# A change to a kernel

A Trainium2 kernel in raw Bass. Each change is traced through the code before it is run; then its result is given, and at the end why.

## The inputs

The reference program's inputs, by name, type and shape:

~~~text
L0_attn_a_X: float32 [4, 512, 128]
L0_attn_a_W_Q: float32 [128, 128]
L0_attn_a_W_K: float32 [128, 128]
L0_attn_a_W_V: float32 [128, 128]
L0_attn_b_time_maa_x: float32 [128]
L0_attn_b_time_maa: float32 [4, 1, 1, 128]
L0_attn_b_maa_w1: float32 [128, 128]
L0_attn_b_maa_w2: float32 [4, 32, 128]
L0_attn_b_decay_w1: float32 [64, 128]
L0_attn_b_decay_w2: float32 [64, 128]
L0_attn_b_aaa_w1: float32 [16, 128]
L0_attn_b_aaa_w2: float32 [16, 128]
L0_attn_b_kkk_w1: float32 [16, 128]
L0_attn_b_kkk_w2: float32 [16, 128]
L0_attn_b_gate_w1: float32 [128, 128]
L0_attn_b_gate_w2: float32 [128, 128]
L0_attn_b_ma_w1: float32 [16, 128]
L0_attn_b_ma_w2: float32 [16, 128]
L0_attn_b_mk_w1: float32 [16, 128]
L0_attn_b_mk_w2: float32 [16, 128]
L0_attn_b_time_decay: float32 [128]
L0_attn_b_time_faaaa: float32 [128]
L0_attn_b_time_aaaaa: float32 [128]
L0_attn_b_time_misc_a: float32 [128]
L0_attn_b_time_misc_k: float32 [128]
L0_attn_b_Wr: float32 [128, 128]
L0_attn_b_Wk: float32 [128, 128]
L0_attn_b_Wv: float32 [128, 128]
L0_attn_b_Wo: float32 [128, 128]
L0_attn_b_ln_w: float32 [128]
L0_attn_b_ln_b: float32 [128]
L0_ffn_Wqkv: float32 [6, 128, 3072]
L0_ffn_q_scale: float32 [6, 64]
L0_ffn_k_scale: float32 [6, 64]
L0_ffn_Wo: float32 [6, 1024, 128]
L0_ffn_ln_g: float32 [6, 128]
L0_ffn_ln_b: float32 [6, 128]
L0_ffn_W1: float32 [6, 128, 682]
L0_ffn_b1: float32 [6, 682]
L0_ffn_W2: float32 [6, 341, 128]
L0_ffn_b2: float32 [6, 128]
~~~

## The kernel

This version passes the check below. Parts that the changes do not touch are left out, as marked.

~~~python
from collections import namedtuple
from contextlib import ExitStack
import numpy as np
import concourse.bass as bass
from concourse import mybir
F32 = mybir.dt.float32
I32 = mybir.dt.int32
ALU = mybir.AluOpType
ACT = mybir.ActivationFunctionType
AX = mybir.AxisListType
P = 128
DIM = 128
BATCH, SEQ = 4, 512
EPS = 1e-5
LOWEST = -3.0e38
DEPTH, HEADS, HD, WINDOW = 6, 16, 64, 32
# ... lines 17 to 19 left out
TILES = DEPTH * BATCH * SEQ // P
# ... lines 21 to 24 left out
def retention(nc, shared, ins, x_dram, tables, scales):
    x, ident = shared["x"], shared["ident"]
    with ExitStack() as ctx:
# ... lines 28 to 155 left out
        def _(act):
# ... lines 157 to 169 left out
            for n in range(RET_TILES + 1):
# ... lines 171 to 176 left out
                if n < RET_TILES:
# ... lines 178 to 180 left out
                    act.activation(e[:, n % 2, :], banks[3 + n % 2][:, :], ACT.Exp, bias=neg_max[:, n:n + 1],
# ... lines 182 to 187 left out
        def _(dve):
# ... lines 189 to 211 left out
            def stack_tables(first):
                for n in range(first, min(first + ROT_EACH, 4 * DEPTH)):
                    layer, kind = n // 4, n % 4
                    s = qk_scale[:, kind // 2, layer, :].rearrange("p (f d) -> p f d", f=2)
                    if kind % 2:
                        s = s[:, ::-1, :]
                    dve.tensor_tensor(shared["rot"][:, layer, :, kind, :].rearrange("p t (f d) -> p t f d", f=2),
                                      base[:, :, kind, :].rearrange("p t (f d) -> p t f d", f=2),
                                      s.unsqueeze(1).broadcast_to([P, 4, 2, HD // 2]), ALU.mult)
            def output(n):
                dve.wait_ge(pe_o, n + 1)
                dve.tensor_tensor(x[:, n, :], banks[7][:, 0:DIM], x[:, n, :], ALU.add).then_inc(x_set, 1)
# ... lines 224 to 262 left out
        def _(pool):
            def inverse_std(b):
# ... lines 265 to 267 left out
                pool.tensor_scalar(rstd[:, rows], meanvar[:, rows, 1], EPS, 1.0, ALU.add, ALU.mult).then_inc(var_set, 1)
                pool.wait_ge(var_set, b + 1)
                pool.tensor_tensor(rstd[:, rows], rstd[:, rows], mhalf[:, :], ALU.pow).then_inc(rstd_set, 1)
            def join(b, i, to):
# ... lines 272 to 274 left out
                pool.tensor_tensor(to[:, b % 2, :], turned[:, i, :], turned[:, i + 1, :], ALU.add).then_inc(joined, 1)
# ... lines 276 to 285 left out
GROUPS = TILES // 4
NAMES = (
# ... lines 288 to 290 left out
    "pe_center", "center_sq", "center_set", "pe_var", "std_read", "std_set", "xn_set", "xg_set",
    "pe_gate0", "pe_gate1", "pe_gate2", "pe_lin0", "pe_lin1", "pe_lin2", "gelu0", "gelu1", "gelu2",
    "hid0", "hid1", "hid2", "pe_down", "x_set",
) + tuple(f"{kind}_{c}" for kind in ("proj", "rotated", "squared", "summed", "roped", "united", "turned", "kept")
# ... lines 295 to 298 left out
HALVED = {
    ("gate", 1), ("gate", 2), ("k0", 1), ("k0", 2), ("k0", 3), ("k1", 0),
    ("k1", 1), ("lin", 0), ("lin", 1), ("q0", 1), ("q0", 3), ("q1", 0),
# ... lines 302 to 304 left out
Group = namedtuple("Group", ("number", "layer", "row", "pair", "half"))
def ffn_stack(nc, shared, w):
    xo, ident, rot, mask = shared["x"], shared["ident"], shared["rot"], shared["mask"]
    with ExitStack() as ctx:
# ... lines 309 to 316 left out
        vec = sb("vec", [P, 2, 9])
        center_m = sb("center_m", [P, P])
        mean_m = sb("mean_m", [P, P])
        eps = sb("eps", [P, 1])
# ... lines 321 to 348 left out
        std = sb("std", [P, SEQ])
        hid = sb("hid", [P, 3, SEQ])
        work = [ps(f"work{n}") for n in range(4)]
        bank_s = [ps("bank_s0"), ps("bank_s1")]
        bank_o = ctx.enter_context(nc.psum_tensor(shared["tag"] + "bank_o", [P, 2, 512], F32))
        done, passed = shared["done"], shared["passed"]
# ... lines 355 to 358 left out
        tile0, group0, layer0 = run * TILES, run * GROUPS, run * DEPTH
        x0 = run * (GROUPS + BATCH) + BATCH
# ... lines 361 to 367 left out
        def is_slot(n, which):
            return isinstance(n, int) and n == which
        BANK = {
# ... lines 371 to 382 left out
            "wa2": 3,
            "ct": 1,
            "w2": 3,
            "p_v0": (2, 2, 3, 3),
            "va": 1,
            "wg2": 1,
# ... lines 389 to 394 stand in the diff
                return
            eng.wait_ge(done[name], tile + (tile0 + 1))
        def wait_group(eng, name, group):
            group = group.number if isinstance(group, Group) else group
            if isinstance(group, int) and not 0 <= group < GROUPS:
                return
            eng.wait_ge(done[name], group + (group0 + 1))
        def wait_x(eng, group):
            if isinstance(group, int) and not -BATCH <= group < GROUPS:
                return
            eng.wait_ge(done["x_set"], group + (x0 + 1))
        def apart(eng, n):
            if not isinstance(n, int):
                eng.sem_inc(passed, 1)
        def live(tile):
            return not isinstance(tile, int) or 0 <= tile < TILES
# ... lines 411 to 416 stand in the diff
                    def of(lag, k=n // 4):
                        return Group(group + (k - lag), layer + (k - lag) // 4, (k - lag) % 4, (k - lag) % 2,
                                     (odd + (k - lag) // 4) % 2)
                    def at(lag, n=n):
                        return tile + (n - lag), (n - lag) % 4, of(0, (n - lag) // 4)
                    body(tile + n, n % 4, group + n // 4, at, of)
# ... lines 423 to 425 left out
        def _(sp):
# ... lines 427 to 432 left out
            def load_mlp(layer):
                half = layer % 2
                sp.dma_start(w_1[:, half, :, :], w["w1"][layer]).then_inc(mlp_in, 16)
                sp.dma_start(w_2[:, half, :, :], w["w2"][layer]).then_inc(mlp_in, 16)
                sp.dma_start(vec[:, half, :], w["vec"][layer]).then_inc(mlp_in, 16)
            def spread_values(layer, n):
# ... lines 439 to 444 left out
                if not (isinstance(tile, int) and tile < 2):
# ... lines 446 to 453 left out
            def spread_probs(layer, n):
# ... lines 455 to 460 left out
                if not (isinstance(tile, int) and tile < 2):
# ... lines 462 to 519 left out
        def _(pe):
            def spans(pieces):
                return [slice(SEQ // pieces * k, SEQ // pieces * (k + 1)) for k in range(pieces)]
            def project(t, T, g, c):
                if not live(t):
                    return
                if c == FIRST_IN and T == 0:
                    wait_x(pe, g.number - BATCH)
# ... lines 528 to 531 left out
                bank = work[(BANK["p_" + c][T] + g.row) % 4]
                pieces = 4 if 6 * t + PARTS[c] < QUARTERED[run] else 2 if (c, T) in HALVED else 1
                for s in spans(pieces):
                    col = 512 * PARTS[c] + s.start
                    last = pe.matmul(bank[:, s], xst[:, g.row, P * T:P * (T + 1)],
                                     w_qkv[:, g.half, col:col + 512 // pieces], start=True, stop=True)
                last.then_inc(done["proj_" + c], 1)
            def turn(t, T, g, c):
# ... lines 540 to 542 left out
                bank = work[(BANK["t_" + c][T] + g.row) % 4]
                for n in range(4):
                    last = pe.transpose(bank[:, P * n:P * (n + 1)], roped[:, CHUNKS.index(c), T % 2, P * n:P * (n + 1)],
# ... lines 546 to 563 left out
            def weigh(t, T, g, j):
                if not live(t):
                    return
                if j == 0:
                    pe.wait_ge(v_in[T % 2], (2 * g.number + (tile0 // 2 + T // 2 + 1)) * 32)
                    apart(pe, t)
                    pe.wait_ge(p_in[T % 2], (2 * g.number + (tile0 // 2 + T // 2 + 1)) * 128)
# ... lines 571 to 584 left out
            def project_out(t, T, g):
# ... lines 586 to 590 left out
                bank = work[(BANK["wo"][T] + g.row) % 4]
                for n in range(PAIRS):
                    last = pe.matmul(bank[:, 0:P], w_o[:, g.half, n, :], o_t[:, T % 2, n, :], start=n == 0, stop=n == PAIRS - 1)
                last.then_inc(done["pe_wo"], 1)
            def center(g):
                if not live_group(g):
                    return
                wait(pe, "mid_set", 4 * g.number + 3)
                bank = work[(BANK["ct"] + g.row) % 4]
                for s in spans(2 if ("center", 0) in HALVED else 1):
                    last = pe.matmul(bank[:, s], center_m[:, :], mshift[:, g.pair, s], start=True, stop=True)
                last.then_inc(done["pe_center"], 1)
            def variance(g):
                if not live_group(g):
                    return
                wait_group(pe, "center_sq", g)
                bank = work[(BANK["va"] + g.row) % 4]
                for s in spans(2 if ("variance", 0) in HALVED else 1):
                    last = pe.matmul(bank[:, s], mean_m[:, :], c_sq[:, s], start=True, stop=True)
                last.then_inc(done["pe_var"], 1)
            def up(g, kind, k):
                if not live_group(g):
# ... lines 613 to 626 stand in the diff
                    last = pe.matmul(bank[:, :], w_2[0:n, g.half, k, :], hid[0:n, k, :], start=k == 0, stop=k == 2)
                last.then_inc(done["pe_down"], 1)
            def turn_in(s):
                pe.wait_ge(xn_nat, 16 * run + 4 * s + 4)
                for n in range(4):
                    last = pe.transpose(work[s][:, P * n:P * (n + 1)],
                                        natural(s)[:, P * n:P * (n + 1)], ident[:, :])
                last.then_inc(x_turned, 1)
            def turn_back(s):
                if s == BATCH - 1:
                    wait_x(pe, GROUPS - 1)
# ... lines 638 to 644 left out
            def slot(N, T, G, at, of):
                if T == 0:
# ... lines 647 to 649 left out
                    up(of(4), "lin", 0)
                    wait_group(pe, "gelu1", G - 4)
                    project(*at(4), "q0")
                    wait(pe, "kept_k0", N - 6)
                    up(of(4), "lin", 1)
                    wait(pe, "ot_set", N - 10)
                    weigh(*at(9), 0)
# ... lines 657 to 667 stand in the diff
                    scores(*at(6), 0)
                    scores(*at(6), 1)
                    wait(pe, "kept_k1", N - 6)
                    project(*at(4), "q1")
                    wait(pe, "kept_q1", N - 6)
                    project_out(*at(10))
# ... lines 674 to 679 left out
                elif T == 1:
# ... lines 681 to 696 left out
                    up(of(4), "lin", 2)
                    if is_slot(N, TILES + 13):
# ... lines 699 to 701 left out
                    project(*at(4), "k1")
                    wait(pe, "kept_k1", N - 6)
                    project(*at(4), "q1")
                    wait(pe, "masked0", N - 7)
                    wait(pe, "masked1", N - 7)
                    scores(*at(6), 0)
# ... lines 708 to 714 stand in the diff
                    project(*at(4), "k0")
                    wait(pe, "squared_q1", N - 5)
# ... lines 717 to 722 stand in the diff
                    weigh(*at(9), 0)
                    weigh(*at(9), 1)
                    wait(pe, "squared_k0", N - 4)
                    turn(*at(6), "q0")
                    wait(pe, "squared_q0", N - 4)
# ... lines 728 to 734 stand in the diff
                    wait(pe, "masked0", N - 7)
                    wait(pe, "masked1", N - 7)
                    scores(*at(6), 0)
                    scores(*at(6), 1)
# ... lines 739 to 745 stand in the diff
                    turn(*at(5), "k0")
                    wait(pe, "v_out0", N - 6)
                    project(*at(5), "v0")
                    wait_group(pe, "std_read", G - 3)
                    turn(*at(5), "q0")
# ... lines 751 to 754 left out
                elif T == 3:
# ... lines 756 to 773 left out
                    up(of(3), "gate", 2)
                    wait(pe, "kept_q1", N - 6)
                    project(*at(4), "q1")
                    wait(pe, "v_out1", N - 7)
                    up(of(3), "gate", 0)
                    wait(pe, "squared_k1", N - 4)
                    project_out(*at(10))
# ... lines 781 to 786 stand in the diff
            pe.wait_ge(consts_set, N_CONSTS * (run + 1))
            for s in range(BATCH):
                turn_in(s)
            wait_x(pe, -1)
            slots(pe, slot)
            turn_back(BATCH - 1)
        @block.scalar
        def _(act):
            def square(t, T, g, c):
# ... lines 796 to 801 left out
                act.activation(sq[:, i % 2, :], work[(BANK["p_" + c][T] + g.row) % 4][:, :], ACT.Square
                               ).then_inc(done["squared_" + c], 1)
            def guess(t, T, g):
# ... lines 805 to 808 left out
                act.activation(y_n[:, :], ssq[:, T % 2, :, :].rearrange("p c h -> p (c h)"), ACT.Ln,
                               scale=float(2 ** RSQRT_SHIFT)).then_inc(done["log_set"], 1)
                wait(act, "log_set", t)
                act.activation(y_n[:, :], y_n[:, :], ACT.Exp, bias=shift_back[:, :], scale=-0.5
                               ).then_inc(done["guessed"], 1)
            def keep(t, T, g, c):
# ... lines 815 to 818 left out
                src = work[(BANK["t_" + c][T] + g.row) % 4][:, :].rearrange("p (g n) -> p g n", g=4)
# ... lines 820 to 826 left out
            def values_out(t, T, g, gp):
# ... lines 828 to 831 left out
                if live(t - 3):
                    act.wait_ge(v_in[(T - 3) % 2], (2 * g.number + (tile0 // 2 + (T - 3) // 2 + 1)) * 32)
                act.copy(v_nat[:, T, gp, :, :],
                         work[(BANK[f"p_v{gp}"][T] + g.row) % 4][:, :].rearrange("p (h d) -> p h d", d=HD)
# ... lines 836 to 858 left out
            def center_square(g):
                if not live_group(g):
                    return
                wait_group(act, "pe_center", g)
                wait_group(act, "pe_var", g.number - 1)
                act.activation(c_sq[:, :], work[(BANK["ct"] + g.row) % 4][:, :], ACT.Square).then_inc(done["center_sq"], 1)
            def center_out(g):
# ... lines 866 to 868 left out
                for k in range(3):
                    wait_group(act, f"pe_gate{k}", g.number - 1)
                    wait_group(act, f"pe_lin{k}", g.number - 1)
                act.copy(x_c[:, :], work[(BANK["ct"] + g.row) % 4][:, :]).then_inc(done["center_set"], 1)
            def log_var(g):
                if not live_group(g):
                    return
                wait_group(act, "pe_var", g)
                wait_group(act, "xn_set", g.number - 1)
                act.activation(std[:, :], work[(BANK["va"] + g.row) % 4][:, :], ACT.Ln, bias=eps[:, :]).then_inc(done["std_read"], 1)
            def inv_std(g):
                if not live_group(g):
                    return
                wait_group(act, "std_read", g)
                act.activation(std[:, :], std[:, :], ACT.Exp, scale=-0.5).then_inc(done["std_set"], 1)
                if isinstance(g.number, int) and g.number == GROUPS - 1:
                    act.preload_act_table_set(GELU_TABLE)
            def gain_bias(g):
                if not live_group(g):
# ... lines 888 to 890 left out
                act.activation(x_c[:, :], x_c[:, :], ACT.Identity, bias=vec[:, g.half, 1:2], scale=vec[:, g.half, 0:1]
                               ).then_inc(done["xg_set"], 1)
            def gelu(g, k):
# ... lines 894 to 897 left out
                wait_group(act, "pe_down", g.number - 1)
                act.activation(hid[0:n, k, :], work[(BANK[f"wg{k}"] + g.row) % 4][0:n, :], ACT.Gelu, bias=vec[0:n, g.half, 2 + k:3 + k]
                               ).then_inc(done[f"gelu{k}"], 1)
            def enter(s):
                act.wait_ge(x_turned, BATCH * run + s + 1)
                act.copy(xst[0:64, s, 0:SEQ], work[s][0:64, :])
                act.copy(xst[64:P, s, 1:SEQ + 1], work[s][64:P, :]).then_inc(done["x_set"], 1)
            def slot(N, T, G, at, of):
# ... lines 906 to 922 left out
                elif T == 1:
# ... lines 924 to 929 left out
                    values_again(*at(7))
                    values_out(*at(6), 1)
                    square(*at(4), "k1")
                    exponent(*at(7), 0)
                    square(*at(4), "q1")
                    keep(*at(5), "q1")
# ... lines 936 to 945 stand in the diff
                    values_again(*at(7))
                    keep(*at(6), "k1")
                    exponent(*at(7), 0)
                    square(*at(4), "q1")
                    exponent(*at(7), 1)
                    square(*at(4), "k1")
                    values_out(*at(6), 0)
                    log_var(of(3))
                    keep(*at(5), "k0")
                    inv_std(of(3))
# ... lines 956 to 961 left out
                    gain_bias(of(3))
                    exponent(*at(6), 1)
                elif T == 3:
# ... lines 965 to 971 left out
                    gelu(of(3), 2)
                    square(*at(4), "q1")
                    gelu(of(3), 0)
                    keep(*at(5), "q0")
                    gelu(of(3), 1)
                    if live_group(G - 3) and not is_slot(G - 3, GROUPS - 1):
# ... lines 978 to 985 left out
        def _(dve):
            def rotate(t, T, g, c):
# ... lines 988 to 993 left out
                kind = 0 if c[0] == "q" else 2
                src = work[(BANK["p_" + c][T] + g.row) % 4][:, :]
                table = rot[:, g.layer, T, :, :]
                cosine = table[:, kind, :].unsqueeze(1).broadcast_to([P, 8, HD])
                sine = table[:, kind + 1, :].rearrange("p (f d) -> p f d", f=2).unsqueeze(1).broadcast_to([P, 8, 2, HD // 2])
# ... lines 999 to 1003 left out
            def sum_squares(t, T, g, c):
# ... lines 1005 to 1008 left out
                dve.tensor_reduce(ssq[:, T % 2, i, :], sq[:, i % 2, :].rearrange("p (h d) -> p h d", h=8),
                                  AX.X, ALU.add).then_inc(done["summed_" + c], 1)
            def norms(t, T, g, step):
# ... lines 1012 to 1027 left out
                else:
                    wait(dve, "norm2", t)
                    wait(dve, "united_k1", t - 2)
                    dve.scalar_tensor_tensor(rnorm[:, T % 2, :, :].rearrange("p c h -> p (c h)"), u, 1.5, y,
                                             ALU.add, ALU.mult).then_inc(done["unit_set"], 1)
            def mask_max(t, T, g, j):
# ... lines 1034 to 1039 left out
                for hp in range(PAIRS):
                    last = dve.tensor_tensor_reduce(s_m[:, T % 2, j, hp, :], bank_s[j][:, 64 * hp:64 * hp + 64],
                                                    mask[:, first:first + 2 * WINDOW], 1.0, LOWEST, ALU.add, ALU.max,
                                                    smax[:, T % 2, j, hp:hp + 1])
                last.then_inc(done[f"masked{j}"], 1)
            def sum_probs(t, T, g, j):
# ... lines 1046 to 1049 left out
                dve.tensor_reduce(psum_p[:, j, :], s_m[:, T % 2, j, :, :], AX.X, ALU.add
# ... lines 1051 to 1057 left out
            def turn_probs(t, T, g, j):
# ... lines 1059 to 1061 left out
                if live(t - 1):
                    dve.wait_ge(p_in[(T - 1) % 2], (2 * g.number + (tile0 // 2 + (T - 1) // 2 + 1)) * 128)
                dve.transpose(p_turned[:, :, j, :, :].rearrange("p f h q -> p h f q"), s_m[:, T % 2, j, :, :]
                              ).then_inc(done[f"turned_p{j}"], 1)
            def mid(t, T, g):
# ... lines 1067 to 1069 left out
                if T == 0:
                    wait_x(dve, g.number - 2)
                bank = work[(BANK["wo"][T] + g.row) % 4]
                for rows, first in ((slice(0, 64), P * T), (slice(64, P), P * T + 1)):
                    last = dve.tensor_tensor(mshift[rows, g.pair, first:first + P], bank[rows, 0:P],
                                             xst[rows, g.row, first:first + P], ALU.add)
                last.then_inc(done["mid_set"], 1)
            def mid_norm(g):
                if not live_group(g):
                    return
                wait_group(dve, "std_set", g)
                wait_group(dve, "center_set", g)
                dve.tensor_tensor(x_c[:, :], x_c[:, :], std[:, :], ALU.mult).then_inc(done["xn_set"], 1)
            def hidden(g, k):
                if not live_group(g):
                    return
                n = min(P, HID - P * k)
# ... lines 1087 to 1099 stand in the diff
                        to = natural(BATCH - 1)[rows, :]
                    last = dve.scalar_tensor_tensor(to, bank[rows, :], vec[rows, g.half, 8:9],
                                                    mshift[rows, g.pair, first:first + SEQ], ALU.add, ALU.add)
                last.then_inc(done["x_set"], 1)
            def normed(first, last):
                dve.wait_ge(x_rstd, 2 * run + (1 if first == 0 else 2))
# ... lines 1106 to 1112 left out
            def add_to_outer(s):
                dve.wait_ge(pe_back, BATCH * run + s + 1)
                rows = xo[:, 4 * s:4 * s + 4, :]
                dve.tensor_tensor(rows, early[s][:, :].rearrange("p (t d) -> p t d", t=4), rows, ALU.add
                                  ).then_inc(x_added, 1)
            def slot(N, T, G, at, of):
                if T == 0:
                    rotate(*at(4), "k0")
                    norms(*at(5), 0)
                    hidden(of(4), 0)
                    rotate(*at(4), "q0")
                    turn_probs(*at(8), 1)
                    hidden(of(4), 1)
# ... lines 1126 to 1145 left out
                elif T == 1:
# ... lines 1147 to 1156 left out
                    hidden(of(4), 2)
                    if is_slot(N, TILES + 13):
# ... lines 1159 to 1165 left out
                elif T == 2:
                    rotate(*at(4), "k0")
                    norms(*at(5), 0)
                    invert(*at(8), 0)
                    rotate(*at(4), "q0")
                    mask_max(*at(7), 0)
# ... lines 1172 to 1177 stand in the diff
                        for s in range(BATCH - 1):
                            turn_round(s)
                    mask_max(*at(7), 1)
                    norms(*at(5), 2)
                    sum_squares(*at(4), "q0")
                    norms(*at(5), 3)
# ... lines 1184 to 1188 left out
                    mask_max(*at(6), 0)
                    sum_probs(*at(7), 1)
                    mid(*at(10))
                    sum_squares(*at(4), "k1")
                    sum_squares(*at(4), "q1")
                    invert(*at(7), 1)
# ... lines 1195 to 1201 stand in the diff
                    sum_squares(*at(4), "q0")
                    turn_probs(*at(8), 0)
                    norms(*at(5), 2)
                    sum_probs(*at(7), 1)
                    norms(*at(5), 3)
                    sum_squares(*at(4), "k0")
# ... lines 1208 to 1232 left out
        def _(pool):
            def rope(t, T, g, c):
# ... lines 1235 to 1239 left out
                pool.tensor_tensor(roped[:, i, T % 2, :], rot_c[:, i % 2, :], rot_s[:, i % 2, :], ALU.add
# ... lines 1241 to 1264 left out
            def inverse_std(n, first, last):
                pool.wait_ge(x_stats, 32 * run + 16 + last)
                cols = slice(first, last)
                pool.tensor_scalar(rstd[:, cols], meanvar[:, cols, 1], EPS, 1.0, ALU.add, ALU.mult).then_inc(x_var, 1)
                pool.wait_ge(x_var, 3 * run + 1 + n)
                pool.tensor_tensor(rstd[:, cols], rstd[:, cols], mhalf[:, cols], ALU.pow).then_inc(x_rstd, 1)
            def slot(N, T, G, at, of):
# ... lines 1272 to 1324 left out
            pool.memset(eps[:, :], EPS).then_inc(consts_set, 1)
# ... lines 1326 to 1332 left out
MATS = ("maa1", "maa2", "r", "k", "v", "o", "gate1", "gate2", "wa1", "wa2", "k1", "k2", "ones", "mean")
VECS = ("maa_x", "maa0", "maa1", "maa2", "maa3", "decay", "faaaa", "aaaaa", "misc_a", "misc_k", "ln_w", "ln_b")
# ... lines 1335 to 1342 left out
    for engine, names in order.items():
# ... lines 1344 to 1354 left out
def mixer(nc, shared, ins):
    with ExitStack() as ctx:
# ... lines 1357 to 1369 left out
        vec = {n: vecs[:, i:i + 1] for i, n in enumerate(VECS)}
        vec["pick"] = vecs[:, len(VECS):len(VECS) + HS]
        mixer_inputs(nc, shared, ins, mats, vecs, mat, vec, kept)
        mixer_scan(nc, shared, ins, mat, vec, kept)
# ... lines 1374 to 1385 left out
RINGED = [n for kind, b in PE_IN for n in {"early": [(f, b) for f in EARLY], "late": [(f, b) for f in LATE],
                                           "seconds": [(f, b) for f in SECONDS], "ss": [("ss", b)]}.get(kind, [])]
READ_BY = {"gate1": "gate_t", "wa1": "low_wa", "k1": "low_k", "r": "r_out", "k": "k0", "v": "v_out", "g": "g_out",
           "decay": "z_neg", "a": "a", "ma": "ma", "mk": "mk", "kkk": "kk0", "ss": "ss"}
def in_order():
    pe, dve, pool = [], [("consts",)], [(n, b) for b in ALL_B for n in ("var", "rstd")]
    for kind, b in PE_IN:
        pe += {"turn": [("turn", b)], "lo": [("lo", b)], "log_a": [("pe_log", b, 0), ("pe_log", b, 1)],
               "log_b": [("pe_log", b, 2), ("pe_log", b, 3)], "ss": [("pe_ss", b)],
               "early": [("pe_" + f, b) for f in EARLY], "late": [("pe_" + f, b) for f in LATE],
               "seconds": [("pe_" + f, b) for f in SECONDS]}[kind]
# ... lines 1397 to 1404 left out
    for kind, b in DVE_IN:
        dve += {"xm": [("xm_part", b, g) for g in range(4)], "outs": [("k0", b), ("v_out", b)],
                "keys": [("kk0", b)], "shares": [("k_part", b)],
                "cum": [("cum", b)],
                "ss": [("ss", b)]}[kind]
    dve += [("w_first",)] + [(n, b) for n in ("w", "w_mk", "half_step", "inv_norm", "kk", "b", "k_out", "rk", "kk_out",
                                              "b_scaled", "r_scaled", "k_scaled") for b in ALL_B] + [("last_w",)]
    for kind, b in POOL_IN:
        pool += [("xm", b, g) for g in range(4)] if kind == "xm" else [("kept_share", b)]
    return {"pe": pe, "act": act, "dve": dve, "pool": pool}
def mixer_inputs(nc, shared, ins, mats, vecs, mat, vec, kept):
    x, ident = shared["x"], shared["ident"]
    with ExitStack() as ctx:
# ... lines 1418 to 1430 left out
        half = sb("half", [P, 1])
# ... lines 1432 to 1453 left out
        done, need = counted(ctx, nc, "mixin", in_order())
# ... lines 1455 to 1462 left out
        def _(pe):
# ... lines 1464 to 1489 left out
            def product(name, b, m, rhs, rows=every):
# ... lines 1491 to 1495 left out
                else:
                    before, of = RINGED[n - 6]
                    need(pe, (READ_BY[before], of))
# ... lines 1499 to 1511 left out
            def seconds(b):
# ... lines 1513 to 1515 left out
                product("decay", b, "wa2", low_wa[0:64, :], slice(0, 64))
                product("a", b, "wa2", low_wa[64:96, :], slice(64, 96))
                product("ma", b, "wa2", low_wa[96:128, :], slice(96, 128))
# ... lines 1519 to 1561 left out
        def _(act):
# ... lines 1563 to 1578 left out
            for b in ALL_B:
# ... lines 1580 to 1592 left out
                done(act.activation(z_sig[:, b, :], ringed("decay", b)[:, :], ACT.Sigmoid, bias=vec["decay"]), "z_sig", b)
                done(act.activation(z_neg[:, b, :], ringed("decay", b)[:, :], ACT.Relu, bias=negs[:, 0:1], scale=-1.0),
                     "z_neg", b)
                need(act, ("pe_a", b))
                done(act.activation(a[:, b, :], ringed("a", b)[:, :], ACT.Sigmoid, bias=negs[:, 2:3], scale=-1.0), "a", b)
                need(act, ("pe_ma", b))
                done(act.activation(ma[:, b, :], ringed("ma", b)[:, :], ACT.Sigmoid, bias=negs[:, 3:4], scale=-1.0),
                     "ma", b)
                need(act, ("pe_mk", b))
                done(act.activation(mk[:, b, :], ringed("mk", b)[:, :], ACT.Sigmoid, bias=vec["misc_k"]), "mk", b)
                need(act, ("z_sig", b))
                done(act.activation(z_abs[:, b, :], z_sig[:, b, :], ACT.Abs, bias=mhalf[:, 0:1]), "abs", b)
# ... lines 1605 to 1608 left out
            for b in ALL_B:
                need(act, ("abs", b))
                done(act.activation(z_abs[:, b, :], z_abs[:, b, :], ACT.Ln, bias=half[:, :]), "ln_sig", b)
            act.preload_act_table_set(TABLE)
            for b in ALL_B:
                need(act, ("ss", b))
                done(act.activation(guess[:, b, :], ss[:, b, :], ACT.Ln), "ln_ss", b)
# ... lines 1616 to 1635 left out
        def _(dve):
# ... lines 1637 to 1649 left out
            def mixed(b):
# ... lines 1651 to 1656 left out
                done(dve.scalar_tensor_tensor(mix[:, b % 2, :], xx[:, b, :], vec["maa_x"], xt, ALU.mult, ALU.add),
                     "mix", b)
            def xm_part(b):
                if b > 1:
                    need(dve, ("pe_v", b - 2))
                for g in range(4):
                    need(dve, ("pe_log", b, g))
                    done(dve.scalar_tensor_tensor(xm_of(b, g), banks[g % 2][:, :], vec[f"maa{g}"], xx[:, b, :],
                                                  ALU.add, ALU.mult), "xm_part", b, g)
# ... lines 1666 to 1671 left out
            def keys(b):
                need(dve, ("pe_kkk", b), ("k0", b))
                done(dve.tensor_tensor(kk0[:, b, :], ringed("kkk", b)[:, :], k0[:, b, :], ALU.add), "kk0", b)
# ... lines 1675 to 1678 left out
            def cumulate(b):
                need(dve, ("z_sig", b))
                done(dve.tensor_tensor_scan(cum[:, b, :], gate[:, :, :].rearrange("p c t -> p (c t)"), z_sig[:, b, :],
                                            0.0, ALU.mult, ALU.add), "cum", b)
# ... lines 1683 to 1734 left out
            for b in ALL_B:
                need(dve, ("w", b), ("mk", b))
                done(dve.scalar_tensor_tensor(z_neg[:, b, :], z_neg[:, b, :], -0.5, mk[:, b, :], ALU.add, ALU.mult),
# ... lines 1738 to 1742 left out
            for b in ALL_B:
                need(dve, ("half_step", b))
                done(dve.scalar_tensor_tensor(guess[:, b, :], guess_sq[:, b, :], 1.5, guess[:, b, :],
                                              ALU.add, ALU.mult), "inv_norm", b)
# ... lines 1747 to 1749 left out
            for b in ALL_B:
                need(dve, ("kk", b), ("kept_share", b))
                done(dve.scalar_tensor_tensor(a[:, b, :], a[:, b, :], -1.0, kk0[:, b, :], ALU.add, ALU.mult), "b", b)
# ... lines 1753 to 1756 left out
            for b in ALL_B:
                need(dve, ("k_out", b), ("r_out", b))
                done(dve.scalar_tensor_tensor(ma[:, b, :], r_of(b), vec["faaaa"], k0[:, b, :], ALU.mult, ALU.mult),
# ... lines 1760 to 1774 left out
            dve.tensor_scalar(kept["ln_w_half"][:, :], vec["ln_w"], -0.5, None, ALU.mult)
# ... lines 1776 to 1778 left out
        def _(pool):
            for b in ALL_B:
                rows = slice(4 * b, 4 * b + 4)
                need(pool, ("consts",), ("st", b, "whole", 3))
                done(pool.tensor_scalar(rstd[:, rows], meanvar[:, rows, 1], EPS, 1.0, ALU.add, ALU.mult), "var", b)
                need(pool, ("var", b))
                done(pool.tensor_tensor(rstd[:, rows], rstd[:, rows], mhalf[:, :], ALU.pow), "rstd", b)
            def whole_xm(b):
                for g in range(4):
                    need(pool, ("xm_part", b, g))
                    done(pool.tensor_tensor(xm_of(b, g), xm_of(b, g), xc[:, b, 1:SEQ + 1], ALU.add), "xm", b, g)
# ... lines 1790 to 1802 left out
SCAN_FILLS = tuple(n + str(i) for n in ("k", "kk", "r", "b") for i in range(4))
# ... lines 1804 to 1848 left out
def mixer_scan(nc, shared, ins, mat, vec, kept):
    with ExitStack() as ctx:
# ... lines 1851 to 1860 left out
        update = seen[:, 0, :, :, :]
# ... lines 1862 to 1867 left out
        eps = sb("eps", [P, 1])
        banks = [ctx.enter_context(nc.psum_tensor(f"scan_bank{n}", [P, 512], F32)) for n in range(8)]
        done, need = counted(ctx, nc, "scan", scan_order())
# ... lines 1871 to 1885 left out
        def in_pairs(bank):
            return bank[:, :].rearrange("p (s c j) -> p s c j", s=SCAN_STEPS, j=2)
# ... lines 1888 to 1915 left out
        def _(pe):
            def fill(p, f):
# ... lines 1918 to 1921 left out
                bank = fill_bank(p, f)
                if f == "last":
                    to = bank[:, 0:SCAN_COLS * HS].rearrange("p (c j) -> p c j", j=HS)
                    for j in range(HS):
                        last = pe.matmul(to[:, :, j], spread[:, j, :], r_last, start=True, stop=True)
                else:
                    source = by_time[f[:-1]][:, :, p * SCAN_STEPS:(p + 1) * SCAN_STEPS]
                    to = in_pairs(bank).rearrange("p s c j -> p c s j")
# ... lines 1930 to 2011 left out
        def _(act):
# ... lines 2013 to 2049 left out
            def logarithm(b):
                need(act, ("pe_var", b))
                done(act.activation(guess[:, b, :], banks[4 + b][:, :], ACT.Ln, bias=eps[:, :]), "var_ln", b)
# ... lines 2053 to 2075 left out
        def _(dve):
            dve.memset(state[:, 0, :, :], 0.0)
            dve.tensor_copy(state[:, 1, :, :], vec["pick"].unsqueeze(1).broadcast_to([P, SCAN_COLS, HS]))
            dve.memset(eps[:, :], EPS_HEAD)
            done(dve.tensor_tensor(center[:, :], ident[:, :], mat["mean"], ALU.subtract), "start")
            need(dve, ("start",))
            def feed(p, i):
                f = "k" + str(i)
# ... lines 2084 to 2094 left out
            for i in range(4):
                f = "kk" + str(i)
# ... lines 2097 to 2099 left out
            for p in range(SCAN_BLOCKS):
                for s in range(SCAN_STEPS):
# ... lines 2102 to 2113 left out
                    done(dve.tensor_reduce(u[:, :, :], seen[:, 0, :, :, :], AX.X, ALU.add), "u", p, s)
# ... lines 2115 to 2122 left out
                    done(dve.tensor_tensor(state[:, 0, :, :], state[:, 0, :, :], vk[:, slot, :, :], ALU.add),
                         "v_added", p, s)
                    need(dve, ("rank_one", p, s), ("v_added", p, s))
                    done(dve.tensor_tensor(state[:, :, :, :], state[:, :, :, :], update, ALU.add), "state", p, s)
# ... lines 2127 to 2134 left out
            def enter(c):
                need(dve, ("carry", c - 1), ("entry", 1))
                done(dve.tensor_tensor(entry[:, :, c, :], carried(c - 1), local[:, :, c - 1, :], ALU.add), "entry", c)
            def widen_s(c):
                need(dve, ("entry", c))
                done(dve.tensor_reduce(row_sum[:, c, :], entering(c), AX.X, ALU.add), "sum", c)
                need(dve, ("sum", c))
                done(dve.scalar_tensor_tensor(centered[:, c, :, :], row_sum[:, c, :].unsqueeze(2).broadcast_to(
                    [P, BATCH, HS]), -1.0 / HS, entering(c), ALU.mult, ALU.add), "centered", c)
# ... lines 2144 to 2153 left out
            done(dve.tensor_tensor(items, state[:, 0, :, :].rearrange("p c j -> p j c").unsqueeze(3).broadcast_to(
                [P, HS, SCAN_COLS, HS]), vec["pick"].unsqueeze(1).unsqueeze(1).broadcast_to([P, HS, SCAN_COLS, HS]),
                ALU.mult), "items")
            tail = PIECE - 1 - READ_STEPS
            done(dve.tensor_reduce(yz_at[:, tail:PIECE - 1, :, :], seen[:, 1 + ring - READ_STEPS:1 + ring, :, :, :],
                                   AX.X, ALU.add), "y_tail")
            done(dve.tensor_reduce(yz_at[:, PIECE - 1, :, :], seen[:, 1, :, :, :], AX.X, ALU.add), "y_last")
# ... lines 2161 to 2168 left out
            def output(b):
                need(dve, ("pe_out", b))
                rows = x[:, 4 * b:4 * b + 4, :]
                done(dve.tensor_tensor(rows, banks[b][:, :].rearrange("p (t d) -> p t d", t=4), rows, ALU.add), "out", b)
# ... lines 2173 to 2175 left out
            for b in ALL_B:
                need(dve, ("bonus", b))
                done(dve.scalar_tensor_tensor(bonus[:, b, :], bonus[:, b, :], vec["ln_b"], kept["g"][:, b, :],
                                              ALU.add, ALU.mult), "gated_bonus", b)
# ... lines 2180 to 2182 left out
            for b in ALL_B:
                need(dve, ("guess_sq", b))
                done(dve.scalar_tensor_tensor(guess_sq[:, b, :], banks[4 + b][:, :], EPS_HEAD, guess_sq[:, b, :],
                                              ALU.add, ALU.mult), "half_step", b)
                need(dve, ("half_step", b), ("guess_w", b))
                done(dve.scalar_tensor_tensor(guess[:, b, :], guess_sq[:, b, :], -3.0, guess[:, b, :],
                                              ALU.add, ALU.mult), "scale", b)
# ... lines 2190 to 2192 left out
                done(dve.tensor_tensor(gated[:, b, :], gated[:, b, :], bonus[:, b, :], ALU.add), "gated", b)
# ... lines 2194 to 2216 left out
def program(nc, ins, out, phases=("retention", "stack0", "mixer", "stack1")):
    with ExitStack() as ctx:
# ... lines 2219 to 2226 left out
        shared["done"] = {n: ctx.enter_context(nc.semaphore("ffn_" + n)) for n in NAMES}
# ... lines 2228 to 2232 left out
        stack_weights = {k: ins["table_ffn_" + k] for k in ("qkv", "wo", "w1", "w2", "vec")}
# ... lines 2234 to 2250 left out
    half = np.arange(0, HD, 2, dtype=f)
# ... lines 2252 to 2260 left out
    half = DIM // 2
# ... lines 2262 to 2282 left out
def stack_layout(ins):
# ... lines 2284 to 2290 left out
    w2 = ins.pop("L0_ffn_W2")
    up = np.zeros((DEPTH, DIM, 6, P), f)
    down = np.zeros((DEPTH, P, 3, DIM), f)
    vec = np.zeros((DEPTH, P, 9), f)
    vec[:, :, 0], vec[:, :, 1] = ins.pop("L0_ffn_ln_g"), ins.pop("L0_ffn_ln_b")
    vec[:, :, 8] = ins.pop("L0_ffn_b2")
    for k in range(3):
        n = min(P, HID - P * k)
        for kind, first in enumerate((HID, 0)):
            rows = slice(first + P * k, first + P * k + n)
            up[:, :, 3 * kind + k, 0:n] = w1[:, :, rows]
            vec[:, 0:n, 2 + 3 * kind + k] = b1[:, rows]
        down[:, 0:n, k] = w2[:, P * k:P * k + n]
    return {"ffn_qkv": np.concatenate([p.reshape(DEPTH, DIM, 512) for p in parts], -1),
            "ffn_wo": wo.transpose(0, 2, 5, 4, 3, 1, 6).reshape(DEPTH, P, PAIRS, DIM),
            "ffn_w1": up, "ffn_w2": down, "ffn_vec": vec}
def arrange(inputs):
# ... lines 2308 to 2321 left out
    mats = {
# ... lines 2323 to 2326 left out
        "wa2": placed(((0, w["decay_w2"]), (64, w["aaa_w2"]), (96, w["ma_w2"])), False),
# ... lines 2328 to 2341 left out
    t["vec"] = np.concatenate([np.stack([vecs[n] for n in VECS], 1), t.pop("pick")], 1)
    ins.update({"table_" + k: np.ascontiguousarray(v) for k, v in t.items()})
    return ins
def kernel(**inputs):
# ... lines 2346 to 2349 left out
    ins = {k: nc.dram_tensor(k, v.shape, mybir.dt.from_np(v.dtype), kind="ExternalInput").ap()
           for k, v in arrays.items()}
    out = nc.dram_tensor("out", (BATCH, SEQ, DIM), F32, kind="ExternalOutput").ap()
    program(nc, ins, out)
    return run_bass_kernel_spmd(nc, [arrays], core_ids=[0]).results[0]["out"]
~~~

## The check

Each version is built for the chip and then run in the instruction-level simulator with its race detector on. The run must end, and the outputs must be finite and agree with the reference within bounds. A version can fail by a data race, a semaphore race, a deadlock, NaN or inf, wrong values, a read of memory that it has not written, or a refusal by the build. The simulator fills memory that was never written with NaN and refuses most reads of bytes that still belong to an earlier tile.

## Change 1, to the kernel above

~~~diff
--- before.py
+++ after.py
@@ -389,6 +389,7 @@
             "wg0": 3,
             "wg1": 2,
         }
+        CLOSING_BANK = {**BANK, "wa2": 0, "w2": 2}
         FIRST_IN, LAST_IN = "k0", "v0"
         def wait(eng, name, tile):
             if isinstance(tile, int) and not 0 <= tile < TILES:
@@ -411,6 +412,10 @@
         def live_group(group):
             group = group.number if isinstance(group, Group) else group
             return not isinstance(group, int) or 0 <= group < GROUPS
+        def closing(group):
+            return is_slot(group.number if isinstance(group, Group) else group, GROUPS - 1)
+        def bank_of(name, g):
+            return work[((CLOSING_BANK if closing(g) else BANK)[name] + g.row) % 4]
         def slots(eng, body):
             def run_slots(tile, group, layer, odd, slots_run):
                 for n in range(slots_run):
@@ -613,14 +618,14 @@
                     return
                 wait_group(pe, "xg_set", g)
                 n = min(P, HID - P * k)
-                bank = work[(BANK[("wa" if kind == "lin" else "wg") + str(k)] + g.row) % 4]
+                bank = bank_of(("wa" if kind == "lin" else "wg") + str(k), g)
                 for s in spans(2 if (kind, k) in HALVED else 1):
                     last = pe.matmul(bank[0:n, s], w_1[:, g.half, 3 * (kind == "lin") + k, 0:n], x_c[:, s], start=True, stop=True)
                 last.then_inc(done[f"pe_{kind}{k}"], 1)
             def down(g):
                 if not live_group(g):
                     return
-                bank = work[(BANK["w2"] + g.row) % 4]
+                bank = bank_of("w2", g)
                 for k in range(3):
                     wait_group(pe, f"hid{k}", g)
                     n = min(P, HID - P * k)
@@ -657,11 +662,13 @@
                     weigh(*at(9), 1)
                     wait(pe, "squared_k0", N - 4)
                     turn(*at(6), "k1")
-                    wait_group(pe, "hid0", G - 4)
+                    if not closing(G - 4):
+                        wait_group(pe, "hid0", G - 4)
                     turn(*at(6), "q1")
                     wait(pe, "squared_q0", N - 4)
                     project(*at(7), "v1")
-                    wait_group(pe, "hid1", G - 4)
+                    if not closing(G - 4):
+                        wait_group(pe, "hid1", G - 4)
                     project(*at(4), "k1")
                     wait(pe, "masked0", N - 7)
                     wait(pe, "masked1", N - 7)
@@ -708,7 +715,8 @@
                     scores(*at(6), 1)
                     wait(pe, "v_out1", N - 6)
                     turn(*at(5), "q1")
-                    wait_group(pe, "hid2", G - 4)
+                    if not closing(G - 4):
+                        wait_group(pe, "hid2", G - 4)
                     turn(*at(5), "k0")
                 elif T == 2:
                     wait(pe, "squared_k1", N - 5)
@@ -717,6 +725,8 @@
                     project(*at(4), "q0")
                     wait(pe, "kept_q1", N - 6)
                     center(of(3))
+                    if closing(G - 3):
+                        variance(of(3))
                     wait(pe, "kept_k0", N - 6)
                     down(of(4))
                     wait(pe, "ot_set", N - 10)
@@ -728,7 +738,8 @@
                     project(*at(7), "v0")
                     wait_group(pe, "center_sq", G - 3)
                     turn(*at(6), "k1")
-                    wait_x(pe, G - 4)
+                    if not closing(G - 3):
+                        wait_x(pe, G - 4)
                     project(*at(4), "q1")
                     wait(pe, "kept_q0", N - 6)
                     project(*at(4), "k1")
@@ -739,7 +750,8 @@
                     wait(pe, "v_out0", N - 7)
                     project(*at(6), "v0")
                     wait(pe, "kept_k1", N - 6)
-                    variance(of(3))
+                    if not closing(G - 3):
+                        variance(of(3))
                     wait(pe, "squared_q1", N - 4)
                     project_out(*at(10))
                     wait(pe, "squared_k1", N - 4)
@@ -781,6 +793,8 @@
                     wait_group(pe, "gelu2", G - 3)
                     turn(*at(5), "q0")
                     wait(pe, "squared_q1", N - 4)
+                    if closing(G - 3):
+                        wait_x(pe, G - 4)
                     up(of(3), "gate", 1)
                     wait_group(pe, "gelu0", G - 3)
                     turn(*at(5), "k0")
@@ -936,10 +950,13 @@
                     keep(*at(5), "k0")
                 elif T == 2:
                     square(*at(4), "k0")
+                    if closing(G - 3):
+                        center_square(of(3))
                     center_out(of(3))
                     guess(*at(5))
                     square(*at(4), "q0")
-                    center_square(of(3))
+                    if not closing(G - 3):
+                        center_square(of(3))
                     keep(*at(6), "q0")
                     heads_out(*at(9))
                     values_out(*at(7), 0)
@@ -1087,13 +1104,13 @@
                 wait_group(dve, f"pe_lin{k}", g)
                 wait_group(dve, f"gelu{k}", g)
                 h = hid[0:n, k, :]
-                dve.scalar_tensor_tensor(h, work[(BANK[f"wa{k}"] + g.row) % 4][0:n, :], vec[0:n, g.half, 5 + k:6 + k], h, ALU.add, ALU.mult
+                dve.scalar_tensor_tensor(h, bank_of(f"wa{k}", g)[0:n, :], vec[0:n, g.half, 5 + k:6 + k], h, ALU.add, ALU.mult
                                          ).then_inc(done[f"hid{k}"], 1)
             def finish(g):
                 if not live_group(g):
                     return
                 wait_group(dve, "pe_down", g)
-                bank = work[(BANK["w2"] + g.row) % 4]
+                bank = bank_of("w2", g)
                 for rows, first in ((slice(0, 64), 0), (slice(64, P), 1)):
                     to = xst[rows, g.row, first:first + SEQ]
                     if isinstance(g.number, int) and g.number == GROUPS - 1:
@@ -1172,6 +1189,8 @@
                     turn_probs(*at(8), 1)
                     turn_probs(*at(8), 0)
                     norms(*at(5), 1)
+                    if closing(G - 3):
+                        mid_norm(of(3))
                     finish(of(4))
                     if is_slot(N, TILES + 10):
                         wait_x(dve, GROUPS - 2)
@@ -1195,7 +1214,8 @@
                     mask_max(*at(6), 1)
                     norms(*at(4), 0)
                     rotate(*at(3), "q0")
-                    mid_norm(of(3))
+                    if not closing(G - 3):
+                        mid_norm(of(3))
                 elif T == 3:
                     rotate(*at(4), "k0")
                     norms(*at(5), 1)
~~~

### Trace

1. Hunks in order.
   - `CLOSING_BANK` puts "wa2" at 0 and "w2" at 2 where BANK has 3 and 3.
   - `closing` and `bank_of` choose that table for group GROUPS-1.
   - `up` and `down` on PE take their PSUM bank through `bank_of`.
   - PE, T 0 and 1: waits on `hid0`, `hid1` and `hid2` are skipped when group G-4 is the closing one.
   - PE, T 2: `variance(of(3))` moves to directly after `center(of(3))` for the closing group. The `wait_x(pe, G - 4)` is skipped there and set in T 3 before `up(of(3), "gate", 1)`.
   - ACT, T 2: `center_square(of(3))` moves ahead of `center_out(of(3))` for the closing group.
   - DVE: `hidden` and `finish` use `bank_of`, and `mid_norm(of(3))` moves ahead of `finish(of(4))` in T 2 for the closing group.

2. Numbers. TILES = 6*4*512/128 = 96, so GROUPS = 24 and the closing group is 23, row 3. `closing(G - 3)` holds at G = 26 and `closing(G - 4)` at G = 27. Banks for row 3, where printed:
   - ct: (1+3)%4 = 0
   - va: (1+3)%4 = 0
   - wg0: (3+3)%4 = 2
   - wg1: (2+3)%4 = 1
   - wg2: (1+3)%4 = 0
   - wa2, now: (0+3)%4 = 3
   - w2, now: (2+3)%4 = 1

   The entries for wa0 and wa1 are in lines left out.

3. The names. At G = 26 and 27 `is_slot` needs a Python integer. If G were a runtime value, `closing` would be False and the old path would run. The last groups must be integers already, because `inv_std` tests `isinstance(g.number, int) and g.number == GROUPS - 1`. `bank_of` receives Group objects at all its call sites, and both dictionaries hold every key used. This part closes.

4. The early variance: can it start, and when? At G = 26, T = 2, N = 106. PE issues `center(23)`, which waits `mid_set` 95. Tile 95 gets `mid(*at(9))` at N = 104, two slots earlier. `center` writes `work[0]` and increments `pe_center`. `variance(23)` then has one wait, `wait_group(pe, "center_sq", g)`, and its matmul writes `work[(BANK["va"] + g.row) % 4]`, again `work[0]`, with start=True.

5. Who else reads `work[0]` for group 23? There are two ACT instructions that read what `center` wrote there. `center_square` reads `work[(BANK["ct"] + g.row) % 4]` into `c_sq` and increments `center_sq`. `center_out` copies the same bank into `x_c` and increments `center_set`.

   Before the change ACT issued `center_out`, `guess`, `square`, `center_square`. ACT's queue is FIFO, so `center_sq` came from a later reader of the bank than the copy.

   Now, for group 23, ACT issues `center_square` first and `center_out` second. `center_sq` therefore rises before the copy has read the bank.

6. Does something else order the variance matmul after the copy?
   - On PE, only `center(of(3))` precedes it, followed by `if closing(G - 3): variance(of(3))`. Nothing on PE waits for `center_set` there.
   - On ACT, `center_out` has printed waits on `pe_gate{k}` and `pe_lin{k}` of group 22. These are PE events from before T = 2, so they do not hold the matmul back. Lines 866 to 868 of `center_out` are left out.
   - Could a hidden wait force the opposite order, making the copy wait for `pe_var` 23? In the passing code `center_out` stood ahead of `center_square` on ACT, and `variance` needs `center_sq`. Such a wait would have stopped the passing version, so it cannot be there. Even with it, the copy would read variances instead of centred values.

   The pair is unordered: a PE write to `work[0]` against an ACT read of `work[0]`, on the same 128 partitions and columns.

7. What this means on the machine. As soon as `center_square` completes, PE may write bank 0 while ACT runs the copy of that bank. The Trainium skill's PSUM page says that a TensorE write and a ScalarE read in one bank and quadrant at once raise a collision, with no arbitration, and that colliding reads return wrong data. It asks for a semaphore guard per bank. Here none exists in either direction. Where the matmul gets ahead, `x_c` also receives the mean of squares. The race needs no rare timing, because both instructions are released by the same event, the end of `center_square`.

8. Is a deadlock met earlier? PE blocks in `variance(23)` on `center_sq`. ACT in T 2 first runs `square(*at(4), "k0")` on tile 102, which is past the end. It then reaches `center_square(23)`, which waits `pe_center` 23 (issued) and `pe_var` 22 (from G = 25). It proceeds, and so does PE.

   On DVE, `mid_norm(23)` waits `std_set` 23 and `center_set` 23. ACT reaches `log_var` and `inv_std` in T 2 after dead-tile work, and `log_var` needs `pe_var` 23 and `xn_set` 22. None of these printed waits needs `finish(22)`. `down(22)` needs `hid0` to `hid2` of group 22, which DVE issues in T 0 and 1 before `mid_norm`. No cycle shows.

9. The moved `wait_x`. Group 22 has row 2, so w2 uses BANK 3 and gives bank (3+2)%4 = 1, read by `finish(22)`. For group 23 gate 2 writes bank 0, gate 0 writes bank 2 and gate 1 writes bank 1. The moved wait stands directly before gate 1, so the bank is guarded. Gate 2 on bank 0 waits `xg_set`; `mid_norm` leads to that through `xn_set` and itself waits `std_set`, which follows the read of va.

10. The skipped hid waits and the new w2 bank. `down(23)` writes bank 1 after `hid0` alone for k = 0. Its earlier reader `gelu1` is covered by `wait_group(pe, "gelu1", G - 4)` in T 0. Whether wa1 also lies in bank 1, which would let that first matmul overtake `hidden(23, 1)`, depends on an unseen entry and stays open. Lin 2 in bank 3 has no clash with w2 in bank 1.

11. Weighing. The certain fault is the reordered pair on ACT: the variance matmul for group 23 overwrites the bank that `center_out` still has to read, and `center_sq` no longer stands for both readers. A race detector should report it in the first stack's closing group, ahead of any comparison of values. Wrong values come second and deadlock is unlikely. The forecast is a data race on `work[0]`.

Verdict before the run: it fails with a data race (chance of passing: 4 in 100).

### Result

The version failed with a data race.

~~~text
PsumBankConflict: PSUM bank conflict (core 0): PE WRITE(stack0_work0) and the earlier Activation READ(stack0_work0) both use PSUM bank 0, partitions 0-31, and nothing orders them: the earlier instruction is Activation instruction #1866 and engine PE is only synchronized with Activation instructions through #1865.
Prior Instruction I-26961 : ACT TensorCopy wait:S[ffn_pe_lin2]>=23 out=[dt.float32@stack0_x_c_set:[[512, 128], [1, 512]]] in=[dt.float32@stack0_work0_set:[[512, 128], [1, 512]]]  update:S[ffn_center_set]++1
Current Instruction I-21547 :  PE Matmult wait:S[ffn_center_sq]>=24 out=[dt.float32@stack0_work0_set:[[512, 128], [1, 512]]] in=[dt.float32@stack0_c_sq_set:[[512, 128], [1, 512]], dt.float32@stack0_mean_m_set:[[128, 128], [1, 128]]] start_tensor_calc=True stop_tensor_calc=True tile_size=(128, 128) tile_position=(0, 0)  update:S[ffn_pe_var]++1
~~~

## Trying a fix

Steps 5 to 7 found it. Activation #1866 is the `center_out` copy; #1865 is the `center_sq` increment that PE awaits (>=24). The matmul overwrites stack0_work0. PE must also await `center_set`; the closing branch alone needs it, and both moved instructions stay.

~~~diff
--- before.py
+++ after.py
@@ -727,4 +727,5 @@
                     center(of(3))
                     if closing(G - 3):
+                        wait_group(pe, "center_set", G - 3)
                         variance(of(3))
                     wait(pe, "kept_k0", N - 6)
~~~

For group 23 the wait asks `center_set` for 24, which the copy itself raises, so both reads of `work[0]` precede the matmul. The copy's printed waits are on group 22's gates and lins, all issued earlier by PE, so no cycle shows. The main risk is a hidden second fault: `down(23)` writes bank 1 after `hid0` alone, and the bank of "wa1" is in a left-out line. A pass is the likelier outcome. Chance of passing: 76 in 100.

The patched version passed the check.

The pass confirms that the added `center_set` wait orders the closing variance after the copy, and that no deadlock follows; the patched version was not run on a chip. It cures the fault. It keeps both moved instructions. The feared fault in `down(23)` did not show, but no run tested the "w2" hunk alone. By the printed lines, putting `center_out` back ahead of `center_square` on ACT would also restore the order; that was not run.

## Why change 1 failed

The deciding rule is that two engines may not access one PSUM bank and quadrant at once, so something must order their accesses; it comes from the Trainium skill's PSUM page. Before the change, the copy's place ahead of `center_square` in ACT's strict FIFO let one semaphore stand for both reads. By that page the fault is real on a chip too: it can give `PSUM_COLLISION` and wrong read data, or overwritten values in `x_c` (not run).

The trace in hindsight. The forecast was right. Steps 5 and 6 decided it, and they hold.

Step 4's `mid(*at(9))` at N = 104 rests on a left-out T 0 line, and step 6 argued around the unseen head of `center_out`.

Step 10's doubt about wa1 and bank 1 is not settled by the first failure. The patched version keeps those w2 and `hid` edits and passes, so the simulator found no conflict there. Step 8 found no deadlock, and the patched run met none.

To carry over. When two reads of one PSUM bank are swapped on an engine, check which of them raises the semaphore that the bank's next writer waits on, because the earlier reader's increment says nothing of the later one.
